# A change to a kernel

A Trainium2 kernel in raw Bass. Each change is traced through the code before it is run; then its result is given, and at the end why.

## The inputs

From the reference program:

~~~python
kernel_name = 'mk_macaron_d1_jaxref_r8_1e8380'
~~~

The reference program's inputs, by name, type and shape:

~~~text
L0_attn_x: float32 [32, 256, 128]
L0_attn_in_w1: float32 [512, 128]
L0_attn_conv_w1: float32 [256, 1, 4]
L0_attn_conv_b1: float32 [256]
L0_attn_xp_w1: float32 [40, 256]
L0_attn_dtp_w1: float32 [256, 8]
L0_attn_dtp_b1: float32 [256]
L0_attn_A_log1: float32 [256, 16]
L0_attn_Dvec1: float32 [256]
L0_attn_out_w1: float32 [128, 256]
L0_attn_in_w2: float32 [512, 128]
L0_attn_conv_w2: float32 [256, 1, 4]
L0_attn_conv_b2: float32 [256]
L0_attn_xp_w2: float32 [40, 256]
L0_attn_dtp_w2: float32 [256, 8]
L0_attn_dtp_b2: float32 [256]
L0_attn_A_log2: float32 [256, 16]
L0_attn_Dvec2: float32 [256]
L0_attn_out_w2: float32 [128, 256]
L0_ffn_gate_w: float32 [8, 128]
L0_ffn_wg: float32 [8, 512, 128]
L0_ffn_wu: float32 [8, 512, 128]
L0_ffn_wd: float32 [8, 128, 512]
~~~

## The kernel

This version passes the check below. Parts that the changes do not touch are left out, as marked.

~~~python
from contextlib import ExitStack
import concourse.bass as bass
from concourse import mybir
F32 = mybir.dt.float32
F32R = mybir.dt.float32r
I32 = mybir.dt.int32
U32 = mybir.dt.uint32
ALU = mybir.AluOpType
ACT = mybir.ActivationFunctionType
AX_X = mybir.AxisListType.X
P = 128
DMA = 16
EPS = 1e-5
DVE_PRE = [f"{s}{r}" for r in (0, 1) for s in ("lo", "delta")]
ACT_PRE = [f"{s}{r}" for r in (0, 1) for s in (
    "xc0_", "xc1_", "z0_", "z1_", "hi", "relu0_", "abs0_", "relu1_", "abs1_", "exp", "ln")]
PE_PRE = [f"{s}{r}" for r in (0, 1) for s in (
# ... lines 18 to 34 stand in the diff
    return (u + whole) * len(POOL_UNITS) + sum(m < part for m in POOL_UNITS)
def on_pool(n):
    return n % NSTATE in POOL_UNITS
def on_turn(n):
    return n % NSTATE in TURNED_UNITS
def turned_before(u, n):
    whole, part = divmod(n, NSTATE)
    return (u + whole) * len(TURNED_UNITS) + sum(m < part for m in TURNED_UNITS)
def vector_before(u, n):
    whole, part = divmod(n, NSTATE)
    mine = [m for m in range(NSTATE) if m not in POOL_UNITS and m not in TURNED_UNITS]
    return (u + whole) * len(mine) + sum(m < part for m in mine)
def decays_before(u, n):
    return u * NSTATE + n - pool_before(u, n)
def spread_lead(n):
    return 1 if on_pool(n - 1) else 2
def done(steps, name, turn):
    return turn * len(steps) + steps.index(name) + 1
def wait(eng, sem, value):
    if isinstance(value, int) and value <= 0:
        return
    eng.wait_ge(sem, value)
def macaron_kernel(nc, x, gateT, wgT, wuT, wdT, inT, xpT, dtpT, chan, outT, ident, tri, e_rank,
                   e_reset, tile_rank, dest, pad, out):
    T, D = x.shape
    L = 256
    NT = T // P
    NP = T // (2 * L)
    E = gateT.shape[1]
    I = wgT.shape[1] // E
    IC = I // P
    DI = inT.shape[2] // 2
    C = DI // P
    NS = 16
# ... lines 69 to 73 left out
    S = 2
    W = S * L
    G = 4
# ... lines 77 to 81 left out
    assert D == P and C == 2 and I == 512 and W == 512 and NG == NP and NG % 2 == 0
    CONV, CB, DTB, DSK, ALOG = 0, 4, 5, 6, 7
    xn_rows = nc.dram_tensor("token_rows", [T, D], F32, kind="Internal").ap()
    rows = nc.dram_tensor("state_rows", [2, 2 * NS, W], F32, kind="Internal").ap()
    yt = nc.dram_tensor("token_outputs", [2 * T + 4 * TP, D], F32, kind="Internal").ap()
    with ExitStack() as ctx:
# ... lines 88 to 91 left out
        X = sb("X", [P, NT, D])
# ... lines 93 to 103 left out
        id_sb = sb("id_sb", [P, P])
# ... lines 105 to 112 left out
        assert 8 * C * W <= 2 * E * I
        unit = [wgu[:, k * C * W:(k + 1) * C * W] for k in range(8)]
# ... lines 115 to 126 left out
        I1 = sb("I1", [P, 2, NT])
# ... lines 128 to 133 left out
        CW = C * W
        BUF = R * (3 * CW + W) + 3 * CW
        buf = sb("buf", [P, BUF])
        PARTS = 2 * TP + 2 * TP + 4 * I + 4 * I
        with nc.sbuf_tensor("parts", [P, PARTS], F32R) as parts:
# ... lines 139 to 141 left out
        def carve(at, n):
            return buf[:, at:at + n]
        xin = carve(0, 4 * HT * D).rearrange("p (b h d) -> p b h d", h=HT, d=D)
        x_hi = parts[:, 0:2 * TP].rearrange("p (b d) -> p b d", d=TP)
        x_lo = parts[:, 2 * TP:4 * TP].rearrange("p (b d) -> p b d", d=TP)
        w_hi = parts[:, 4 * TP:4 * TP + 4 * I].rearrange("p (b w) -> p b w", w=2 * I)
        w_lo = parts[:, 4 * TP + 4 * I:].rearrange("p (b w) -> p b w", w=2 * I)
# ... lines 149 to 154 left out
        COLS, NB, POOL_B = TILES * HT, 8, 6
# ... lines 156 to 175 left out
        duT = wd_sb[:, Y_BUFS * G * 2:, :].rearrange("p (q c) d -> p q (c d)", c=C)
# ... lines 177 to 183 left out
        Cs = carve(2 * R * CW, R * W).rearrange("p (b w) -> p b w", b=R)
        rest = R * (2 * CW + W)
        prod = carve(rest, 2 * CW).rearrange("p (b w) -> p b w", b=2)
        Bs = carve(rest + 2 * CW, 2 * W).rearrange("p (b w) -> p b w", b=2)
        tmp = over[:, R * CW:(R + 1) * CW]
        xnT = carve(rest + 3 * CW, 2 * W).rearrange("p (b s t) -> p b s t", b=2, s=S)
        gat = carve(rest + 4 * CW, CW)
        assert rest + 5 * CW + 2 * KW * DI == BUF and 14256 + TILES * E <= BUF - 2 * KW * DI
        tapW = carve(BUF - 2 * KW * DI, 2 * KW * DI).rearrange("p (r j d) -> p r j d", r=2, j=KW)
# ... lines 193 to 199 stand in the diff
        zs = [unit[1], unit[5]]
        delta = [unit[2], unit[6]]
        du = [unit[3], unit[7]]
        pairs = [ctx.enter_context(nc.psum_tensor(f"bank{2 * i}_{2 * i + 1}", [P, 1024], F32)) for i in range(4)]
        bank = [pairs[i // 2][:, (i % 2) * 512:(i % 2 + 1) * 512] for i in range(8)]
        B_bank = bank[2:4]
        def turned_bank(n, c):
            last = (vector_before(0, n) - 1) % 2
            return B_bank[last if c else 1 - last]
        def half_in(n, b):
            return 1 if b == (vector_before(0, n) - 1) % 2 else 0
        names = """
# ... lines 212 to 214 left out
            gate_spread shift_all_done xn_act lT_pe lT_act lback_pe stats_done dve_norm act_norm xt_pre vareps_done rstd_done xn_done xt_done xnT_done
# ... lines 216 to 218 left out
            experts_done expA_done dtp_zeroed diag_ready taps_spread taps_ready parts_ready skip_done y_opened BT_pe BT_done duT_pe duT_done scaled_done turned0 turned1 gated du_done dve_pre
            act_pre pe_pre vareps_pre rstd_pre shift_pre res_done pe_post negA_done bcB_ready bc_copied bc_stored C_in0 C_in1 C_in2 C_in3 B_in0 B_in1 dA_ready
            dP_ready0 dP_ready1 mul_done pool_mul_done scan_done0 scan_done1 hC_ready y_done""".split()
# ... lines 222 to 224 left out
        def _(sp):
            for dst, src in [(id_sb[:, :], ident), (tri_sb[:, :], tri), (gate_sb[:, :], gateT),
# ... lines 227 to 259 left out
            def store_rows(u, r):
                sp.wait_ge(s["bc_copied"], u + 1)
                sp.dma_start(rows[r, :, :], bc_out[:, :]).then_inc(s["bc_stored"], DMA)
            def fetch_C(u, r, n):
# ... lines 264 to 267 left out
                sp.dma_start(Cs[:, n % R, :], rows[r, NS + n:NS + n + 1, :].broadcast_to([P, W])
                             ).then_inc(s[f"C_in{n % R}"], DMA)
            def fetch_B(u, r, n):
                j = POOL_UNITS.index(n)
                wait(sp, s["pool_mul_done"], pool_before(u, n) - 1)
                sp.dma_start(Bs[:, j % 2, :], rows[r, n:n + 1, :].broadcast_to([P, W])
                             ).then_inc(s[f"B_in{j % 2}"], DMA)
            def pair_rows(p, last):
                for r in range(2):
                    u = p * 2 + r
                    for n in range(NS):
                        if n + FETCH_C < NS:
# ... lines 280 to 287 stand in the diff
                            load_early(MIDDLE + Y_BUFS + p)
# ... lines 289 to 294 stand in the diff
            for p in range(1, NP - 1):
                pair_rows(p, False)
            pair_rows(NP - 1, True)
            sp.wait_ge(s["gated"], 2 * NP)
            sp.dma_start(wg_sb, wgT).then_inc(s["loaded_w"], DMA)
            sp.dma_start(wu_sb, wuT).then_inc(s["loaded_w"], DMA)
            sp.wait_ge(s["scaled_done"], turned_before(2 * NP, 0))
# ... lines 302 to 318 left out
        def _(pool):
# ... lines 320 to 361 left out
            def rstd(p):
                pool.wait_ge(s["dve_norm"], done(DVE_NORM, "aggr", p))
# ... lines 364 to 370 left out
            def product(p, r, n):
                u = p * 2 + r
                j = POOL_UNITS.index(n)
                turn = pool_before(u, n)
                pool.wait_ge(s[f"B_in{j % 2}"], (u * (len(POOL_UNITS) // 2) + j // 2 + 1) * DMA)
                if j >= 2:
                    pool.wait_ge(s["scan_done1"], u * NS + POOL_UNITS[j - 2] + 1)
                else:
                    wait(pool, s["scan_done1"], (u - 1) * NS + POOL_UNITS[j - 2] + 1)
                pool.wait_ge(s["du_done"], u + 1)
                pool.tensor_tensor(prod[:, j % 2, :].rearrange("p (c w) -> p c w", c=C),
                                   du[r].rearrange("p (c w) -> p c w", c=C),
                                   Bs[:, j % 2, :].unsqueeze(1).broadcast_to([P, C, W]),
                                   ALU.mult).then_inc(s["pool_mul_done"], 1)
            def times_C(p, r, n):
# ... lines 386 to 390 left out
                wait(pool, s["y_done"], N + 1 - R)
                pool.tensor_tensor(hC[:, b, :].rearrange("p (c w) -> p c w", c=C),
                                   hs[:, b, :].rearrange("p (c w) -> p c w", c=C),
                                   Cs[:, b, :].unsqueeze(1).broadcast_to([P, C, W]),
                                   ALU.mult).then_inc(s["hC_ready"], 1)
            def pair(p, first, last):
# ... lines 397 to 404 stand in the diff
                            size_times_input(p + r, 1 - r)
            def size_times_input(p, r):
                pool.wait_ge(s["dve_pre"], done(DVE_PRE, f"delta{r}", p))
                pool.tensor_tensor(du[r], delta[r], xc[r], ALU.mult).then_inc(s["du_done"], 1)
            rstd(0)
            size_times_input(0, 0)
            pair(0, True, False)
            for p in range(1, NP - 1):
                pair(p, False, False)
            pair(NP - 1, False, True)
            moe(1)
        @block.vector
        def _(dve):
# ... lines 418 to 427 left out
            V.tensor_copy(sel[0:LOW, :], id_sb[0:LOW, 0:BC])
            chain(V.tensor_copy(sel[LOW:ROWS, :], id_sb[LOW:ROWS, LOW:LOW + BC]))
            iota = bank[5][:, 0:COLS]
            def moe(m):
                if m == 1:
                    dve.wait_ge(s["hC_ready"], 2 * NP * NS)
# ... lines 434 to 437 left out
                def stats(g):
# ... lines 439 to 441 left out
                def moments(j):
                    if m == 0:
                        dve.wait_ge(s[f"loaded_x{j}"], DMA)
                    for g in range(j * NG // 4, (j + 1) * NG // 4):
                        stats(g)
# ... lines 447 to 457 left out
                def normalise(g, rows):
                    for t in range(ACT_TILES, G):
                        ins = V.tensor_scalar(rows[:, t:t + 1, :], X[:, bass.ds(g * G + t, 1), :],
                                              mean[:, bass.ds(g * G + t, 1)], rs[:, bass.ds(g * G + t, 1)],
                                              ALU.subtract, ALU.mult)
                    return ins
                def normalise_for_logits(g):
                    wait(dve, s["xt_done"], m * NG + g - 3)
                    wait(dve, s[f"xn_stored{g % 4}"], (m * NG + g) // 4 * DMA)
                    normalise(g, rowsN[:, g % 4, :, :]).then_inc(s["xn_done"], 1)
                moments(0)
                for j in range(4):
                    if j < 3:
                        moments(j + 1)
                    if m == 1 and j == 0:
                        dve.wait_ge(s["res_done"], 2 * NP)
# ... lines 474 to 489 left out
                for k in range(2):
# ... lines 491 to 495 left out
                    chain(V.tensor_reduce(I1[:, k, :], one.rearrange("p e t -> p t e"), AX_X, ALU.max))
                    chain(V.tensor_tensor(one, rank_sb[:, :].unsqueeze(2).broadcast_to([P, E, NT]),
                                          I1[:, k, :].unsqueeze(1).broadcast_to([P, E, NT]), ALU.is_equal))
# ... lines 499 to 576 left out
                def four(k):
                    for q in range(4):
                        i = k * 4 + q
                        more = not (isinstance(i, int) and i == TILES - 1)
# ... lines 581 to 594 left out
            def combine(m, g, rows):
                for k in range(2):
                    for t in range(G):
                        xt = X[:, bass.ds(g * G + t, 1), :].rearrange("p t d -> p (t d)")
# ... lines 599 to 629 left out
            def layernorm(p):
                wait(dve, s["act_norm"], done(ACT_NORM, "xn", p - 1))
# ... lines 632 to 636 left out
                dve.wait_ge(s["dve_norm"], done(DVE_NORM, "stats", p))
# ... lines 638 to 641 left out
            def split_lo(p, r):
                dve.wait_ge(s["act_pre"], done(ACT_PRE, f"hi{r}", p))
                V.tensor_tensor(BCs[r][LOW:ROWS, :], bank[6][LOW:ROWS, :], BCs[r][LOW:ROWS, :].bitcast(F32),
                                ALU.subtract).then_inc(s["dve_pre"], 1)
            def step_size(p, r):
                dve.wait_ge(s["act_pre"], done(ACT_PRE, f"ln{r}", p))
                V.tensor_tensor(delta[r], delta[r], pairs[3][:, :], ALU.add).then_inc(s["dve_pre"], 1)
            def gate(u, r):
# ... lines 650 to 654 left out
            def product(p, r, n):
                u = p * 2 + r
                N = u * NS + n
                if n == 0:
                    dve.wait_ge(s["du_done"], u + 1)
                dve.wait_ge(s["bcB_ready"], vector_before(u, n) + 1)
                for c in range(C):
                    wait(dve, s[f"scan_done{c}"], N)
                    V.tensor_tensor(bank[c], du[r][:, c * W:(c + 1) * W], B_bank[vector_before(0, n) % 2], ALU.mult).then_inc(s["mul_done"], 1)
            def scan(p, r, n):
# ... lines 665 to 668 left out
                if on_pool(n):
                    turn = pool_before(u, n)
                    dve.wait_ge(s["pool_mul_done"], turn + 1)
                    for c in range(C):
# ... lines 673 to 677 left out
                        ins.then_inc(s[f"scan_done{c}"], 1)
                    return
                dve.wait_ge(s["dA_ready"], decays_before(u, n) + 1)
                for c in range(C):
                    w = slice(c * W, (c + 1) * W)
                    if on_turn(n):
                        dve.wait_ge(s[f"turned{c}"], turned_before(u, n) + 1)
# ... lines 685 to 688 left out
                    V.tensor_tensor_scan(hs[:, b, w], dA[:, b, c, :, :].rearrange("p s t -> p (s t)"),
                                         source, 0.0, ALU.mult, ALU.add).then_inc(s[f"scan_done{c}"], 1)
            def pair(p, first, last):
                for r in range(2):
                    u = p * 2 + r
                    pv, rv = (p, 1) if r == 0 else (p + 1, 0)
                    prep = not (last and r == 1)
# ... lines 696 to 729 left out
            dve.wait_ge(s["hC_ready"], 2 * NP * NS)
            dve.wait_ge(s["res_done"], 2 * NP - 1)
# ... lines 732 to 739 left out
        def _(act):
            A = nc.scalar
            def moe(m):
                def evacuate(g):
                    act.wait_ge(s["xt_done"], m * NG + g + 1)
                    wait(act, s["lT_pe"], m * NG + g - 1)
                    A.activation(xnTr[:, g % 2, :], bank[g % 2], ACT.Copy).then_inc(s["xnT_done"], 1)
                def normalise_rows(g):
# ... lines 748 to 750 left out
                    for t in range(ACT_TILES):
                        at = g * G + t
                        ins = A.activation(rowsN[:, g % 4, t, :], X[:, at, :], ACT.Identity,
                                           bias=shift_all[:, at:at + 1], scale=rs[:, at:at + 1])
                    ins.then_inc(s["xn_act"], 1)
                def copy_logitsT(q):
                    act.wait_ge(s["lT_pe"], (m * 4 + q + 1) * G)
                    wait(act, s["lback_pe"], m * 4 + q - 1)
                    A.activation(logitsT[:, q % 2, :], bank[4 + q % 2], ACT.Copy).then_inc(s["lT_act"], 1)
                def copy_logits(q):
                    act.wait_ge(s["lback_pe"], m * 4 + q + 1)
                    A.activation(LG[:, q * 4 * G:(q + 1) * 4 * G, :].rearrange("p (j t) e -> p j t e", j=4),
                                 bank[6].rearrange("p (t j e) -> p j t e", t=G, j=4)[:, :, :, 0:E],
                                 ACT.Copy).then_inc(s["logits_act"], 1)
                if m == 1:
                    act.wait_ge(s["res_done"], 2 * NP)
# ... lines 767 to 782 left out
                A.activation(SLf[:, 1, :], SLf[:, 0, :], ACT.Exp).then_inc(s["route_act"], 1)
                NBATCH = 2 * NT // NB
                for k in range(NBATCH):
                    act.wait_ge(s["is_col"], m * NBATCH + k + 1)
                    wait(act, s["hot_pe"], m * NBATCH + k - 1)
                    for j in range(POOL_B, NB):
                        ins = A.activation(hot_col[:, k % 2, j, :], is_col[:, k % 2, j, :], ACT.Copy,
                                           scale=dest1[:, k * NB + j:k * NB + j + 1])
                    ins.then_inc(s["hot_act"], 1)
                act.wait_ge(s["experts_done"], m + 1)
                def high_x(i, b):
                    act.wait_ge(s["turned_pe"], m * TILES + i + 1)
                    wait(act, s["up_pe"], 2 * (m * TILES + i) - 2)
                    A.activation(x_hi[:, b, :], bank[6][:, 0:TP], ACT.Copy).then_inc(s["xhi_act"], 1)
                def expert_of(i):
                    return act.value_load(te[0:1, bass.ds(i, 1)], min_val=0, max_val=E - 1)
                def high_w(i, b, e):
                    wait(act, s["up_pe"], 2 * (m * TILES + i) - 2)
                    wait(act, s["wlo_dve"], m * TILES + i - 1)
                    for k, w in ((0, wg_sb), (1, wu_sb)):
                        ins = A.activation(w_hi[:, b, k * I:(k + 1) * I], w[:, bass.ds(e * I, I)], ACT.Copy)
                    ins.then_inc(s["whi_act"], 1)
                def silu(i, h):
# ... lines 806 to 808 left out
                    A.activation(sg[:, h, :], bank[h][:, :], ACT.Silu).then_inc(s["silu_act"], 1)
                def copy_out(i, q, k):
                    act.wait_ge(s["down_pe"], m * TILES + i + 1)
                    wait(act, s[f"st{q}"], (m * (TILES // 4) + k) * HT * DMA)
                    A.activation(yo[:, q, :, :], bank[7][:, 0:HT * D].rearrange("p (h d) -> p h d", h=HT),
                                 ACT.Copy).then_inc(s["yo_act"], 1)
                def four(k):
                    for q in range(4):
                        i = k * 4 + q
                        more = not (isinstance(i, int) and i == TILES - 1)
# ... lines 819 to 823 left out
                        if not (isinstance(i, int) and i == 0):
# ... lines 825 to 836 left out
            A.activation(negA[:, :, :, :], ch[:, :, :, ALOG:ALOG + NS], ACT.Exp).then_inc(s["expA_done"], 1)
            act.wait_ge(s["negA_done"], 1)
            def step(ins):
                ins.then_inc(s["act_pre"], 1)
            def normalise(p):
                act.wait_ge(s["shift_pre"], p + 1)
                wait(act, s["xt_pre"], p)
                for t in range(G):
                    ins = A.activation(xn4[:, t, :], X[:, bass.ds(p * G + t, 1), :].rearrange("p t d -> p (t d)"),
                                       ACT.Identity, bias=shift[:, t:t + 1], scale=rs[:, t:t + 1])
                ins.then_inc(s["act_norm"], 1)
            def skip(u, r):
                if isinstance(u, int) and u == 0:
                    act.wait_ge(s["y_opened"], C)
                wait(act, s["gated"], u)
                act.wait_ge(s["act_pre"], done(ACT_PRE, f"xc1_{r}", u // 2))
                for c in range(C):
                    ins = A.activation(bank[4 + c], xc[r][:, c * W:(c + 1) * W], ACT.Copy,
                                       scale=ch[:, r, c, DSK:DSK + 1])
                ins.then_inc(s["skip_done"], 1)
            def normT(p):
                act.wait_ge(s["xt_pre"], p + 1)
                wait(act, s["pe_pre"], done(PE_PRE, "z1_1", p - 1))
                src = bank[7].rearrange("p (s t) -> p s t", s=S)
                A.activation(xnT[:, 0, :, :], src, ACT.Copy).then_inc(s["act_norm"], 1)
                A.activation(xnT[:, 1, :, ::-1], src, ACT.Copy).then_inc(s["act_norm"], 1)
            def silus(p, r):
                for c in range(C):
                    act.wait_ge(s["pe_pre"], done(PE_PRE, f"conv{c}_{r}", p))
                    step(A.activation(xc[r][:, c * W:(c + 1) * W], bank[6 + c], ACT.Silu, bias=ch[:, r, c, CB:CB + 1]))
                if not isinstance(p, int) or 2 * p + r >= 2:
                    act.wait_ge(s["gated"], 2 * p + r - 1)
                for c in range(C):
                    act.wait_ge(s["pe_pre"], done(PE_PRE, f"z{c}_{r}", p))
                    step(A.activation(zs[r][:, c * W:(c + 1) * W], bank[6 + c], ACT.Silu))
                A.preload_act_table_set("natural_log_exp_and_others")
            def split_hi(p, r):
                act.wait_ge(s["pe_pre"], done(PE_PRE, f"xdbl{r}", p))
                step(A.activation(BCs[r][:, :], bank[6][0:ROWS, :], ACT.Copy))
                wait(act, s["bc_stored"], (p * 2 + r) * DMA)
                A.activation(bc_out[:, :], bank[6][0:BC, :], ACT.Copy).then_inc(s["bc_copied"], 1)
            def softplus_parts(p, r):
                for c, bk in ((0, bank[6]), (1, bank[7])):
                    act.wait_ge(s["pe_pre"], done(PE_PRE, f"dt{c}_{r}", p))
                    step(A.activation(delta[r][:, c * W:(c + 1) * W], bk[:, :], ACT.Relu,
                                      bias=ch[:, r, c, DTB:DTB + 1]))
                    step(A.activation(tmp[:, c * W:(c + 1) * W], bk[:, :], ACT.Abs,
                                      bias=ch[:, r, c, DTB:DTB + 1]))
            def log1pexp(p, r):
                act.wait_ge(s["act_pre"], done(ACT_PRE, f"abs1_{r}", p))
                step(A.activation(tmp, tmp, ACT.Exp, scale=-1.0))
                act.wait_ge(s["act_pre"], done(ACT_PRE, f"exp{r}", p))
                step(A.activation(pairs[3][:, :], tmp, ACT.Ln, bias=1.0))
            def residual(u, p):
                act.wait_ge(s["pe_post"], u + 1)
                A.activation(X[:, p * G:(p + 1) * G, :], bank[7].rearrange("p (t d) -> p t d", t=G),
                             ACT.Copy).then_inc(s["res_done"], 1)
            def decay(p, r, n):
                u = p * 2 + r
                wait(act, s["scan_done1"], u * NS + n + 1 - R)
                if n == 0:
                    act.wait_ge(s["dve_pre"], done(DVE_PRE, f"delta{r}", p))
                for c in range(C):
                    ins = A.activation(dA[:, n % R, c, :, 1:],
                                       delta[r][:, c * W:(c + 1) * W].rearrange("p (s t) -> p s t", s=S)[:, :, 1:],
                                       ACT.Exp, scale=negA[:, r, c, n:n + 1])
                ins.then_inc(s["dA_ready"], 1)
            def decay_to_bank(p, r, n):
                u = p * 2 + r
                for c in range(C):
                    act.wait_ge(s[f"scan_done{c}"], u * NS + n - 1)
                    A.activation(bank[c], delta[r][:, c * W:(c + 1) * W], ACT.Exp,
# ... lines 909 to 938 stand in the diff
                        elif prep:
# ... lines 940 to 975 stand in the diff
            pair(NP - 1, False, True)
            residual(2 * NP - 1, NP - 1)
            act.wait_ge(s["res_done"], 2 * NP)
            moe(1)
        @block.tensor
        def _(pe):
            M = nc.tensor
            pe.wait_ge(s["loaded_s"], 7 * DMA)
            pe.wait_ge(s["consts"], 2)
            def moe(m):
                def turn(g):
# ... lines 987 to 989 left out
                    for t in range(G):
                        ins = M.transpose(bank[g % 2][:, t * P:(t + 1) * P], rowsN[:, g % 4, t, :], id_sb[:, :])
                    ins.then_inc(s["xt_done"], 1)
                def logits(g):
# ... lines 994 to 997 left out
                    M.matmul(bank[4 + q % 2], gate_pad[:, j, :], xnTr[:, g % 2, :],
                             start=(j == 0), stop=(j == 3)).then_inc(s["lT_pe"], 1)
                def turn_logits(q):
                    pe.wait_ge(s["lT_act"], m * 4 + q + 1)
                    wait(pe, s["logits_act"], m * 4 + q)
                    for t in range(G):
                        ins = M.transpose(bank[6][:, t * P:(t + 1) * P], logitsT[:, q % 2, t * P:(t + 1) * P], id_sb[:, :])
# ... lines 1005 to 1015 left out
                M.matmul(bank[5][:, 0:P], ones_sb[:, :], tri_sb[:, :], start=True, stop=True)
                M.matmul(bank[5][:, P:COLS], ones_sb[:, :], tri_sb[:, 0:COLS - P], start=True, stop=False)
                M.matmul(bank[5][:, P:COLS], ones_sb[:, :], ones_sb[:, 0:COLS - P], start=False,
# ... lines 1019 to 1021 left out
                M.matmul(bank[6][:, 0:E * NT], tri_sb[:, :], flat, start=True, stop=True).then_inc(s["route_pe"], 1)
                M.matmul(bank[7][:, 0:E * NT], ones_sb[:, :], flat, start=True, stop=True).then_inc(s["route_pe"], 1)
                NBATCH = 2 * NT // NB
                for k in range(NBATCH):
# ... lines 1026 to 1028 left out
                    for j in range(NB):
                        ins = M.matmul(bank[4][:, 0:COLS], hot_part[:, k % 2, j, :], hot_col[:, k % 2, j, :],
# ... lines 1031 to 1034 left out
                def turn_slots(i, q, k):
                    pe.wait_ge(s[f"xin{q}"], (m * (TILES // 4) + k + 1) * HT * DMA)
                    wait(pe, s["xlo_dve"], m * TILES + i)
                    for h in range(HT):
                        ins = M.transpose(bank[6][:, h * P:(h + 1) * P], xin[:, q, h, 0:D], id_sb[:, :])
                    ins.then_inc(s["turned_pe"], 1)
                def product(bk, b, at):
                    for c in range(2):
                        cols = slice(at + c * P, at + (c + 1) * P)
                        for j, (w, xx) in enumerate(((w_hi, x_hi), (w_hi, x_lo), (w_lo, x_hi))):
                            ins = M.matmul(bk[:, c * TP:(c + 1) * TP], w[:, b, cols],
                                           xx[:, b, :], start=(j == 0), stop=(j == 2))
                    return ins
                def gate(i, b, h):
# ... lines 1049 to 1053 left out
                    product(bank[h], b, h * 2 * P).then_inc(s["gate_pe"], 1)
                def up(i, b, h):
                    wait(pe, s["hid_dve"], 2 * (m * TILES + i) + h - 1)
                    product(bank[2 + h], b, I + h * 2 * P).then_inc(s["up_pe"], 1)
                def down(i, b, q):
                    pe.wait_ge(s["hid_dve"], 2 * (m * TILES + i) + 2)
                    wait(pe, s["yo_act"], m * TILES + i)
                    for h in range(HT):
                        for c in range(IC):
                            ins = M.matmul(bank[7][:, h * D:(h + 1) * D],
# ... lines 1064 to 1066 left out
                def four(k):
                    for q in range(4):
                        i = k * 4 + q
                        if not (isinstance(i, int) and i == TILES - 1):
                            turn_slots(i + 1, (q + 1) % 4, k + 1 if q == 3 else k)
                        gate(i, q % 2, 0)
                        up(i, q % 2, 0)
                        if not (isinstance(i, int) and i == 0):
                            down(i - 1, (q - 1) % 2, (q - 1) % 4)
                        gate(i, q % 2, 1)
# ... lines 1077 to 1079 left out
                with pe.Fori(1, TILES // 4 - 1) as k:
                    four(k)
                four(TILES // 4 - 1)
                down(TILES - 1, 1, 3)
            moe(0)
            pe.wait_ge(s["yo_act"], TILES)
            pe.wait_ge(s["loaded_m"], 6 * DMA)
# ... lines 1087 to 1103 stand in the diff
                    ins = M.matmul(acc[:, :, j:], tapW[:, r, KW - 1 - j, c * P:(c + 1) * P], xnT[:, r, :, 0:L - j],
                                   start=(j == 0), stop=(j == KW - 1), skip_group_check=True)
                if half == 1:
                    ins.then_inc(s["pe_pre"], 1)
            def project_z(p, r):
                for c in range(C):
                    pe.wait_ge(s["act_pre"], done(ACT_PRE, f"xc{c}_{r}", p))
                    M.matmul(bank[6 + c], in_sb[:, r, DI + c * P:DI + (c + 1) * P],
                             xnT[:, r, :, :].rearrange("p s t -> p (s t)"),
                             start=True, stop=True).then_inc(s["pe_pre"], 1)
            def project_x(p, r):
                pe.wait_ge(s["act_pre"], done(ACT_PRE, f"z0_{r}", p))
                for c in range(C):
                    ins = M.matmul(bank[6][0:ROWS, :], xp_sb[:, r, c, :], xc[r][:, c * W:(c + 1) * W],
                                   start=(c == 0), stop=(c == C - 1))
                ins.then_inc(s["pe_pre"], 1)
            def project_dt(p, r):
                pe.wait_ge(s["dve_pre"], done(DVE_PRE, f"lo{r}", p))
                pe.wait_ge(s["bc_copied"], p * 2 + r + 1)
                pe.wait_ge(s["act_pre"], done(ACT_PRE, f"z1_{r}", p))
                wait(pe, s["res_done"], 2 * p + r - 1)
                for c, bk in ((0, bank[6]), (1, bank[7])):
                    for k in range(2):
                        ins = M.matmul(bk[:, :], dtp_parts[k][:, r, c * P:(c + 1) * P], BCs[r][:, :],
                                       start=(k == 0), stop=(k == 1))
                    ins.then_inc(s["pe_pre"], 1)
# ... lines 1130 to 1135 stand in the diff
                        M.matmul(bank[7][:, t * D:(t + 1) * D], gat[:, c * W + t * P:c * W + (t + 1) * P],
                                 out_sb[:, r, c, :], start=(c == 0), stop=False)
                    ins = M.matmul(bank[7][:, t * D:(t + 1) * D], id_sb[:, :], X[:, (u // 2) * G + t, :],
                                   start=False, stop=True)
                ins.then_inc(s["pe_post"], 1)
            def spread(p, r, n):
                turn = vector_before(p * 2 + r, n)
                if n == 0:
                    pe.wait_ge(s["dve_pre"], done(DVE_PRE, f"lo{r}", p))
                wait(pe, s["mul_done"], 2 * (turn - 1))
                b = vector_before(0, n) % 2
                last = max((m for m in TURNED_UNITS if m < n), default=TURNED_UNITS[-1] - NS)
# ... lines 1148 to 1173 stand in the diff
                        ins = M.transpose(turned_bank(n, c)[:, q * P:(q + 1) * P],
                                          scaled[:, TURNED_UNITS.index(n) % 2, q, c * P:(c + 1) * P], id_sb[:, :])
                    ins.then_inc(s[f"turned{c}"], 1)
            def sum_states(p, r, n):
                N = p * 2 * NS + r * NS + n
                if n == 0:
                    pe.wait_ge(s["skip_done"], p * 2 + r + 1)
                pe.wait_ge(s["hC_ready"], N + 1)
                for c in range(C):
                    ins = M.matmul(bank[4 + c], id_sb[:, :], hC[:, n % R, c * W:(c + 1) * W],
                                   start=False, stop=(n == NS - 1), skip_group_check=True)
                ins.then_inc(s["y_done"], 1)
            def sums(p, r, n, first):
                if n >= SUM_LAG:
                    sum_states(p, r, n - SUM_LAG)
                elif not (first and r == 0):
                    sum_states(p if r else p - 1, 1 - r, n - SUM_LAG + NS)
            def pair(p, first, last):
                for r in range(2):
                    u = p * 2 + r
                    pv, rv = (p, 1) if r == 0 else (p + 1, 0)
                    prep = not (last and r == 1)
                    for n in range(NS):
                        if on_turn(n + 1):
                            turn_back(p, r, n + 1)
                        for m in (n + 1, n + 2):
                            if not on_pool(m) and not on_turn(m) and m - spread_lead(m) == n:
                                if m < NS:
# ... lines 1202 to 1212 stand in the diff
                                project_x(pv, rv)
                            if n == PE_AT["dt"]:
                                project_dt(pv, rv)
                        if n == PE_AT["out"] and not (first and r == 0):
                            project_out(u - 1, 1 - r, lambda: pe.wait_ge(
# ... lines 1218 to 1229 stand in the diff
                         start=True, stop=True).then_inc(s["taps_spread"], 1)
            for c in range(C):
                M.matmul(bank[4 + c].rearrange("p (j d) -> p j d", j=G), ones_sb[:, :], id_sb[:, :].unsqueeze(1).broadcast_to([P, G, P]),
                         start=True, stop=True).then_inc(s["y_opened"], 1)
            pe.wait_ge(s["taps_ready"], 1)
            turn_norm(0)
            for k in range(2 * C):
                convolve(0, 0, k // 2, k % 2)
# ... lines 1238 to 1248 stand in the diff
            pair(NP - 1, False, True)
            for n in range(NS - SUM_LAG, NS):
                sum_states(NP - 1, 1, n)
            project_out(2 * NP - 1, 1, lambda: pe.wait_ge(
                s["res_done"], 2 * NP - 1))
            pe.wait_ge(s["res_done"], 2 * NP)
            moe(1)
def kernel(**inputs):
# ... lines 1257 to 1261 left out
    T, D = x.shape[0] * x.shape[1], x.shape[2]
    wg, wu, wd = a["ffn_wg"], a["ffn_wu"], a["ffn_wd"]
    E, I, _ = wg.shape
    NT, IC = T // P, I // P
    NS, RK = a["attn_A_log1"].shape[1], a["attn_dtp_w1"].shape[1]
    DI = a["attn_A_log1"].shape[0]
    C = DI // P
# ... lines 1269 to 1311 left out
~~~

## The check

Each version is built for the chip and then run in the instruction-level simulator with its race detector on. The run must end, and the outputs must be finite and agree with the reference within bounds. A version can fail by a data race, a semaphore race, a deadlock, NaN or inf, wrong values, a read of memory that it has not written, or a refusal by the build. The simulator fills memory that was never written with NaN and refuses most reads of bytes that still belong to an earlier tile.

## Change 1, to the kernel above

~~~diff
--- before.py
+++ after.py
@@ -18,17 +18,19 @@
     "conv0_", "conv1_", "z0_", "z1_", "xdbl", "dt0_", "dt1_")]
 DVE_NORM = ["stats", "aggr"]
 ACT_NORM = ["xn", "xnT", "xnTrev"]
-DVE_AT = {"gate": 2, "stats": 5, "sum": 5, "lo": 8, "size": 12}
-POOL_AT = {"rstd": 7, "du": 12}
-ACT_AT = {"duT": 0, "skip": 3, "silus": 5, "hi": 7, "res": 8, "parts": 10, "ln": 11, "xn": 12, "BT": 14, "xnT": 14}
-PE_AT = {"conv": 0, "z": 5, "xdbl": 6, "out": 7, "dt": 9, "xt": 13, "BT": 13, "duT": 15}
+DVE_AT = {"stats": 0, "gate": 2, "sum": 5, "lo": 8, "size": 12}
+POOL_AT = {"rstd": 0, "du": 12}
+ACT_AT = {"duT0": 15, "duT1": 0, "xn": 2, "skip": 3, "silus": 4, "xnT": 6, "hi": 7, "res": 8, "BT": 9, "parts": 10, "ln": 11}
+PE_AT = {"duT1": 0, "z": 4, "xt": 5, "xdbl": 6, "out": 7, "dt": 9, "BT": 9, "duT0": 15}
+CONV0_AT, CONV1_AT = {14: 0, 0: 1}, {1: 0, 2: 1}
 SP_AT = {"rows": 9}
 EARLY, MIDDLE, Y_BUFS = 9, 12, 3
 NSTATE = 16
-POOL_UNITS = (5, 9, 12, 15)
-TURNED_UNITS = (4, 8, 11, 14)
-SCALE_AT = {2: 4, 6: 8, 9: 11, 12: 14}
-MUL_LEAD, FETCH_C, FETCH_B, DECAY_LEAD, SUM_LAG = 3, 3, 5, 3, 2
+POOL_UNITS = (4, 9, 12, 15)
+TURNED_UNITS = (3, 8, 11, 14)
+SCALE_AT = {1: 3, 6: 8, 9: 11, 12: 14}
+MUL_AT = {1: 4, 6: 9, 9: 12, 11: 15}
+FETCH_C, FETCH_B, DECAY_LEAD, SUM_LAG = 3, 7, 3, 2
 ACT_TILES = 2
 def pool_before(u, n):
     whole, part = divmod(n, NSTATE)
@@ -193,7 +195,7 @@
         tap_diag = carve(BUF - 2 * KW * DI, 2 * KW * DI).rearrange("p (k j d) -> p k j d", k=2 * C, j=KW)
         BCs = [sb(f"BCs{r}", [ROWS, W], F32R) for r in (0, 1)]
         bc_out = sb("bc_out", [BC, W])
-        BT = I1[:, 0, :].rearrange("p (q n) -> p q n", n=NS)
+        BT = I1[:, :, :].rearrange("p r (q n) -> p r q n", n=NS)
         assert G * NS == NT
         scaled = sb("scaled", [P, 2, G, C * P])
         xc = [unit[0], unit[4]]
@@ -280,8 +282,11 @@
                             fetch_C(u, r, n + FETCH_C)
                         elif not (last and r == 1):
                             fetch_C(u + 1, 1 - r, n + FETCH_C - NS)
-                        if n + FETCH_B < NS and on_pool(n + FETCH_B):
-                            fetch_B(u, r, n + FETCH_B)
+                        if on_pool(n + FETCH_B):
+                            if n + FETCH_B < NS:
+                                fetch_B(u, r, n + FETCH_B)
+                            elif not (last and r == 1):
+                                fetch_B(u + 1, 1 - r, n + FETCH_B - NS)
                         if n == SP_AT["rows"] and not (last and r == 1):
                             store_rows(u + 1, 1 - r)
                         if r == 1 and n == SP_AT["rows"] and MIDDLE + Y_BUFS + p < NG:
@@ -289,6 +294,7 @@
             store_rows(0, 0)
             for n in range(FETCH_C):
                 fetch_C(0, 0, n)
+            fetch_B(0, 0, POOL_UNITS[0])
             for g in range(MIDDLE, MIDDLE + Y_BUFS):
                 load_early(g)
             pair_rows(0, False)
@@ -397,8 +403,8 @@
                 for r in range(2):
                     for n in range(NS):
                         times_C(p, r, n)
-                        if n + MUL_LEAD < NS and on_pool(n + MUL_LEAD):
-                            product(p, r, n + MUL_LEAD)
+                        if n in MUL_AT:
+                            product(p, r, MUL_AT[n])
                         if r == 0 and not last and n == POOL_AT["rstd"]:
                             rstd(p + 1)
                         if n == POOL_AT["du"] and not (last and r == 1):
@@ -909,30 +915,39 @@
                                  scale=negA[:, r, c, n:n + 1]).then_inc(s[f"dP_ready{c}"], 1)
             def columns_of_B(u):
                 act.wait_ge(s["BT_pe"], u + 1)
-                A.activation(BT[:, :, :], bank[6][:, 0:G * NS].rearrange("p (q n) -> p q n", n=NS),
+                A.activation(BT[:, u % 2, :, :], bank[3][:, 0:G * NS].rearrange("p (q n) -> p q n", n=NS),
                              ACT.Copy).then_inc(s["BT_done"], 1)
-            def copy_duT(u):
-                act.wait_ge(s["duT_pe"], u + 1)
-                for k in range(2):
-                    ins = A.activation(duT[:, 2 * k:2 * k + 2, :], bank[6 + k].rearrange("p (q d) -> p q d", q=2), ACT.Copy)
-                ins.then_inc(s["duT_done"], 1)
+            def copy_duT(u, k):
+                act.wait_ge(s["duT_pe"], 2 * u + k + 1)
+                if k == 0:
+                    wait(act, s["scaled_done"], turned_before(u, 0))
+                A.activation(duT[:, 2 * k:2 * k + 2, :], bank[7].rearrange("p (q d) -> p q d", q=2),
+                             ACT.Copy).then_inc(s["duT_done"], 1)
             def scale_by_B(u, n):
                 act.wait_ge(s["BT_done"], u + 1)
-                act.wait_ge(s["duT_done"], u + 1)
+                act.wait_ge(s["duT_done"], 2 * u + 2)
                 wait(act, s["turned1"], turned_before(u, n) - 1)
                 for q in range(G):
                     ins = A.activation(scaled[:, TURNED_UNITS.index(n) % 2, q, :], duT[:, q, :], ACT.Copy,
-                                       scale=BT[:, q, n:n + 1])
+                                       scale=BT[:, u % 2, q, n:n + 1])
                 ins.then_inc(s["scaled_done"], 1)
             def pair(p, first, last):
                 for r in range(2):
                     pv, rv = (p, 1) if r == 0 else (p + 1, 0)
                     prep = not (last and r == 1)
                     for n in range(NS):
-                        if n == ACT_AT["duT"]:
-                            copy_duT(p * 2 + r)
+                        if n == ACT_AT["duT1"]:
+                            copy_duT(p * 2 + r, 1)
                         if n + 1 < NS and on_pool(n + 1):
                             decay_to_bank(p, r, n + 1)
+                        if n == ACT_AT["skip"]:
+                            skip(p * 2 + r, r)
+                        if prep and n == ACT_AT["silus"]:
+                            silus(pv, rv)
+                        if prep and n == ACT_AT["BT"]:
+                            columns_of_B(2 * pv + rv)
+                        if r == 0 and not last and n == ACT_AT["xnT"]:
+                            normT(p + 1)
                         if n + DECAY_LEAD < NS:
                             if not on_pool(n + DECAY_LEAD):
                                 decay(p, r, n + DECAY_LEAD)
@@ -940,36 +955,30 @@
                             decay(pv, rv, n + DECAY_LEAD - NS)
                         if n in SCALE_AT:
                             scale_by_B(p * 2 + r, SCALE_AT[n])
-                        if n == ACT_AT["skip"]:
-                            skip(p * 2 + r, r)
                         if n == ACT_AT["res"] and not (first and r == 0):
                             residual(p * 2 + r - 1, p - 1 if r == 0 else p)
                         if not prep:
                             continue
-                        if n == ACT_AT["silus"]:
-                            silus(pv, rv)
                         if n == ACT_AT["hi"]:
                             split_hi(pv, rv)
                         if n == ACT_AT["parts"]:
                             softplus_parts(pv, rv)
                         if n == ACT_AT["ln"]:
                             log1pexp(pv, rv)
-                        if n == ACT_AT["BT"]:
-                            columns_of_B(2 * pv + rv)
-                        if r == 0 and not last:
-                            if n == ACT_AT["xn"]:
-                                normalise(p + 1)
-                            if n == ACT_AT["xnT"]:
-                                normT(p + 1)
+                        if n == ACT_AT["duT0"]:
+                            copy_duT(2 * pv + rv, 0)
+                        if r == 0 and not last and n == ACT_AT["xn"]:
+                            normalise(p + 1)
             normalise(0)
             normT(0)
             silus(0, 0)
             split_hi(0, 0)
+            columns_of_B(0)
             softplus_parts(0, 0)
             log1pexp(0, 0)
             for n in range(DECAY_LEAD):
                 decay(0, 0, n)
-            columns_of_B(0)
+            copy_duT(0, 0)
             pair(0, True, False)
             for p in range(1, NP - 1):
                 pair(p, False, False)
@@ -1087,17 +1096,18 @@
             def turn_norm(p):
                 pe.wait_ge(s["act_norm"], done(ACT_NORM, "xn", p))
                 if not (isinstance(p, int) and p == 0):
-                    pe.wait_ge(s["dve_pre"], done(DVE_PRE, "delta1", p - 1))
+                    pe.wait_ge(s["act_pre"], done(ACT_PRE, "z1_1", p - 1))
                 for t in range(G):
                     ins = M.transpose(bank[7][:, t * P:(t + 1) * P], xn4[:, t, :], id_sb[:, :])
                 ins.then_inc(s["xt_pre"], 1)
             def convolve(p, r, c, half):
                 if half == 0:
-                    wait(pe, s["duT_done"], 2 * p + r)
                     pe.wait_ge(s["act_norm"], done(ACT_NORM, "xnTrev", p))
-                    if r == 1:
+                    if c == 1:
+                        wait(pe, s["duT_done"], 2 * (2 * p + r))
+                    elif r == 1:
                         pe.wait_ge(s["dve_pre"], done(DVE_PRE, "delta0", p))
-                    elif not (isinstance(p, int) and p == 0):
+                    elif p:
                         pe.wait_ge(s["dve_pre"], done(DVE_PRE, "delta1", p - 1))
                 acc = bank[6 + c].rearrange("p (s t) -> p s t", s=S)
                 for j in (2 * half, 2 * half + 1):
@@ -1130,6 +1140,7 @@
             def project_out(u, r, after):
                 pe.wait_ge(s["gated"], u + 1)
                 wait(pe, s["res_done"], u)
+                pe.wait_ge(s["act_norm"], done(ACT_NORM, "xnTrev", min(u // 2 + 1, NP - 1)))
                 after()
                 for t in range(G):
                     for c in range(C):
@@ -1148,26 +1159,29 @@
                 wait(pe, s[f"scan_done{half_in(last % NS, b)}"], (p * 2 + r) * NS + last + 1)
                 M.matmul(B_bank[vector_before(0, n) % 2], sel[:, n:n + 1].broadcast_to([ROWS, P]), BCs[r][:, :],
                          start=True, stop=True).then_inc(s["bcB_ready"], 1)
-            def turn_B(p, r):
-                pe.wait_ge(s["bc_copied"], 2 * p + r + 1)
-                pe.wait_ge(s["dve_pre"], done(DVE_PRE, f"delta{r}", p))
+            def turn_B(u):
+                pe.wait_ge(s["bc_copied"], u + 1)
+                if u:
+                    pe.wait_ge(s["scan_done0"], (u - 1) * NS + TURNED_UNITS[1] + 1)
                 for q in range(G):
-                    ins = M.transpose(bank[6][:, q * NS:(q + 1) * NS], bc_out[0:NS, q * P:(q + 1) * P], id_sb[0:NS, 0:NS])
+                    ins = M.transpose(bank[3][:, q * NS:(q + 1) * NS], bc_out[0:NS, q * P:(q + 1) * P], id_sb[0:NS, 0:NS])
                 ins.then_inc(s["BT_pe"], 1)
-            def turn_du(p, r):
-                pe.wait_ge(s["du_done"], 2 * p + r + 1)
-                pe.wait_ge(s["BT_done"], 2 * p + r + 1)
-                pe.wait_ge(s["act_norm"], done(ACT_NORM, "xnTrev", min(p + r, NP - 1)))
-                for q in range(G):
+            def turn_du(u, r, k):
+                pe.wait_ge(s["du_done"], u + 1)
+                if k:
+                    pe.wait_ge(s["duT_done"], 2 * u + 1)
+                for q in (2 * k, 2 * k + 1):
                     for c in range(C):
                         at = (q % 2) * C * P + c * P
-                        ins = M.transpose(bank[6 + q // 2][:, at:at + P], du[r][:, c * W + q * P:c * W + (q + 1) * P], id_sb[:, :])
+                        ins = M.transpose(bank[7][:, at:at + P], du[r][:, c * W + q * P:c * W + (q + 1) * P], id_sb[:, :])
                 ins.then_inc(s["duT_pe"], 1)
             def turn_back(p, r, n):
                 u = p * 2 + r
                 pe.wait_ge(s["scaled_done"], turned_before(u, n) + 1)
                 last = max((m for m in TURNED_UNITS if m < n), default=TURNED_UNITS[-1] - NS)
                 wait(pe, s["scan_done1"], u * NS + last + 1)
+                if n == TURNED_UNITS[2] and u + 1 < 2 * NP:
+                    pe.wait_ge(s["BT_done"], u + 2)
                 for c in range(C):
                     wait(pe, s["mul_done"], 2 * (vector_before(u, n) - 1 + c))
                     for q in range(G):
@@ -1202,11 +1216,21 @@
                                     spread(p, r, m)
                                 elif prep:
                                     spread(pv, rv, m - NS)
+                        if prep and n == PE_AT["BT"]:
+                            turn_B(u + 1)
+                        if n == PE_AT["duT1"]:
+                            turn_du(u, r, 1)
+                        if prep and n == PE_AT["duT0"]:
+                            turn_du(u + 1, rv, 0)
                         if n != SUM_LAG:
                             sums(p, r, n, first)
+                        if n in CONV0_AT:
+                            v = u + 1 + (n > NS // 2)
+                            if v < 2 * NP:
+                                convolve(v // 2, v % 2, 0, CONV0_AT[n])
                         if prep:
-                            if 0 <= n - PE_AT["conv"] < 2 * C:
-                                convolve(pv, rv, (n - PE_AT["conv"]) // 2, (n - PE_AT["conv"]) % 2)
+                            if n in CONV1_AT:
+                                convolve(pv, rv, 1, CONV1_AT[n])
                             if n == PE_AT["z"]:
                                 project_z(pv, rv)
                             if n == PE_AT["xdbl"]:
@@ -1218,12 +1242,8 @@
                                 s["act_pre"], done(ACT_PRE, f"z1_{rv}", pv)) if prep else None)
                         if n == PE_AT["xt"] and r == 0 and not last:
                             turn_norm(p + 1)
-                        if n == PE_AT["BT"] and prep:
-                            turn_B(pv, rv)
                         if n == SUM_LAG:
                             sums(p, r, n, first)
-                        if n == PE_AT["duT"] and prep:
-                            turn_du(pv, rv)
             pe.wait_ge(s["diag_ready"], 1)
             for k in range(2 * C):
                 M.matmul(bank[k], ones_sb[:, :], tap_diag[:, k, :, :].rearrange("p j d -> p (j d)"),
@@ -1238,11 +1258,13 @@
             project_z(0, 0)
             project_x(0, 0)
             pe.wait_ge(s["parts_ready"], 1)
+            turn_B(0)
             project_dt(0, 0)
+            pe.wait_ge(s["BT_done"], 1)
             for n in range(2):
                 spread(0, 0, n)
-            turn_B(0, 0)
-            turn_du(0, 0)
+            turn_du(0, 0, 0)
+            convolve(0, 1, 0, 0)
             pair(0, True, False)
             for p in range(1, NP - 1):
                 pair(p, False, False)
~~~

### Trace

1. Hunks in order.
- Schedules: stats, rstd, xn, xnT, silus and xt move. PE's "conv" becomes `CONV0_AT`/`CONV1_AT`, and duT splits into two parts. Pool units become (4,9,12,15) and turned units (3,8,11,14). `MUL_AT` replaces `MUL_LEAD`, and `FETCH_B` is 7.
- `BT` spans both halves of `I1`.
- SP: `fetch_B` crosses into the next unit, with one extra fetch in the prologue.
- Pool: `product` is issued by `MUL_AT`.
- ACT: `columns_of_B` reads bank 3. `copy_duT(u,k)` reads bank 7 only, with `duT_done` counting 2 per u. skip, silus, BT and xnT move ahead of the decays.
- PE `turn_norm`, `convolve`, `project_out`: changed waits on `act_pre`, `duT_done` and `act_norm`.
- PE `turn_B(u)` writes bank 3 behind a `scan_done0` wait. `turn_du(u,r,k)` writes bank 7. `turn_back` gets a `BT_done` wait.
- PE loop order and prologue change.

2. Unit tables. Vector units are 0,1,2,5,6,7,10,13, with `vector_before(0,n)` = 0..7. Spread banks: 0→2, 1→3, 2→2, 5→3, 6→2, 7→3, 10→2, 13→3. For `turned_bank`, `last = (vector_before(0,n)-1) % 2`: n=3 has vb 3, last 0, so c0→bank 3 and c1→bank 2. n=8 has vb 6, last 1, so c0→bank 2 and c1→bank 3. n=11 has vb 7, so c0→bank 3 and c1→bank 2. n=14 has vb 8, so c0→bank 2 and c1→bank 3.

3. SP fetches. Fetches of units 9, 12 and 15 go out at n=2, 5 and 8. The fetch of unit 4 for u+1 goes out at n=13, since 20 % 16 = 4. Is slot 0 free then? The wait is `pool_before(u+1,4)-1` = 4(u+1)-1, which covers the unit 12 product, the last reader of slot 0. The last turn is excluded by `not (last and r == 1)`. `fetch_C` for unit 0 of u+1 is issued just before it; its row-store wait is in left-out lines 264–267.

4. Pool products. `MUL_AT[1]=4` waits on `scan_done1` for unit 12 of u-1 (`POOL_UNITS[-2]`), the previous reader of prod slot 0. At n=9, product 12 waits for scan 4; at n=11, product 15 waits for scan 9. Pool reaches n=11 only through its own earlier `times_C`, so no cycle appears.

5. Prologue progress. PE runs project_x, then `turn_B(0)` (`bc_copied` ≥ 1, which ACT gives in `split_hi(0,0)`), then `project_dt`. ACT runs `columns_of_B(0)` before `softplus_parts`, so `BT_done` reaches 1 and PE passes its wait before spread 1 writes bank 3. `turn_du(0,0,0)` then gives `duT_pe` 1, and ACT's `copy_duT(0,0)` gives `duT_done` 1. PE's `turn_du(0,0,1)` needs `2*u+1` = 1, and ACT's k=1 copy at n=0 needs `duT_pe` 2. No deadlock there.

6. Convolutions. conv0 half 0 for v=1 is in the prologue, half 1 at n=0, conv1 at n=1 and 2. So `pe_pre` rises in the `PE_PRE` order. The c=1 start waits `duT_done` ≥ 2(u+1), so bank 7 has been copied. At u=0, n=14, v=2 needs xnTrev of pair 1: `turn_norm(1)` is at PE n=5, `normT(1)` at ACT n=6. normT's own wait, z1_1 of pair 0, is met at PE n=4. That v=2 conv also needs delta1 of pair 0, made at DVE n=12. Orderly. At the last turn v = 2*NP is suppressed.

7. Bank 7 chain: z1 → `act_pre` z1_1 → turn_norm → normT → project_out, which now waits for xnTrev of `min(u//2+1, NP-1)`. For project_out(0) that is pair 1, finished at ACT n=6 of u=0. project_dt waits `res_done`. `turn_du` k=0 waits `du_done`, which follows delta, and that step read pairs[3]. Closed.

8. Bank 3 after the transposes. `turn_B(u+1)` runs at PE n=9 and spread 13 writes bank 3 later. turn_back(11), at n=10, has c0 in bank 3 and waits `BT_done` ≥ u+2. ACT issues that at its n=9, with no dependence on turned 11. Spread 13 follows on PE. The reader is protected on this side.

9. Bank 3 before the transposes. The last data put there is turned unit 8 of the current turn, half c=1, by `M.transpose(turned_bank(n, c)...)` at PE n=7. Vector reads it in `scan(8)`, c=1, after `turned1`; the source assignment is in lines 685–688, but step 2's map, `turned{c}` and `half_in` fix the bank. `half_in(8,1)` returns 1, so the release of bank 3 is `scan_done1`. `turn_B` waits
`pe.wait_ge(s["scan_done0"], (u - 1) * NS + TURNED_UNITS[1] + 1)`.
For the call with u=1 that is `scan_done0` ≥ 9, half 0 of unit 8, whose data sit in bank 2. Half 1 is the next scan in Vector's c loop.

10. Could another wait imply `scan_done1` ≥ 9? PE's spread(10), just ahead at n=9, writes bank 2 and waits `scan_done{half_in(8,0)}` = `scan_done0` ≥ 9, plus `mul_done` ≥ 10. sums at n=8 needs `hC_ready` for unit 6 only; sums at n=9 is issued after `turn_B`. project_dt, with its wait on lo, comes later too. `bc_copied` ≥ 2 comes from ACT n=7. With R=4 (four C_in semaphores), ACT's strongest scan wait by then is decay(10): `scan_done1` ≥ 7, units 0–6. `decay_to_bank(9)`, at ACT n=8, follows `split_hi` and itself asks only for 8. Rows stores and `gated` concern earlier turns. Nothing orders scan(8) c=1 before the transposes.

11. Consequence: PE writes bank 3 columns 0..63 over all partitions while Vector may be reading the 512 columns of unit 8's half 1. The Trainium skill's PSUM page says a TensorE write and a VectorE read on one bank and quadrant at once is a collision and corrupts the read. The pair recurs on each turn with prep, from u=1 as argument.

12. Contrast: turn_back(8) guards c=1 with `mul_done` ≥ 12, so unit 7's product is out of bank 3; the hole is only the scan.

13. `BT[:, u % 2]`: columns_of_B(u+1) at ACT n=9 precedes scale_by_B(u,11) and (u,14), which read the other half. Reuse two turns later follows on the same engine, after `BT_pe`, which lies behind later transposes. duT k=0 for u+1 waits `scaled_done` 4(u+1), so all scales have finished. Both close.

14. Weighing: no deadlock and no illegal operand was found. The first fault is the unordered PE write and Vector read of bank 3 at unit 9 of the first turn, from waiting on the half that lives in bank 2. The forecast is a data race report on bank 3.

Verdict before the run: it fails with a data race (chance of passing: 5 in 100).

### Result

The version failed with a data race.

~~~text
PsumBankConflict: PSUM bank conflict (core 0): PE WRITE(bank2_3) and the earlier DVE READ(bank2_3) both use PSUM bank 3, partitions 0-31, and nothing orders them: the earlier instruction is DVE instruction #807 and engine PE is only synchronized with DVE instructions through #806.
Prior Instruction I-8087 : DVE TensorScalarPtr wait:S[turned1]>=2 out=[dt.float32@buf_set+512:[[17408, 128], [1, 512]]] in=[dt.float32@over_set+512:[[5120, 128], [1, 512]], 0, dt.float32@bank2_3_set+512:[[1024, 128], [1, 512]]] op0=AluOpType.mult reverse0=False op1=AluOpType.add reverse1=False apply_transpose=False is_tensor_scalar_addr=False is_scalar_tensor_tensor=True is_tensor_tensor_scan=True negate_second_output=False  update:S[scan_done1]++1
Current Instruction I-20794 :  PE Matmult wait:S[scan_done0]>=9 out=[dt.float32@bank2_3_set+512:[[1024, 128], [1, 16]]] in=[dt.float32@id_sb_set:[[128, 16], [1, 16]], dt.float32@bc_out_set:[[512, 16], [1, 128]]] start_tensor_calc=True stop_tensor_calc=True is_transpose=True tile_size=(32, 128) tile_position=(0, 0) 
~~~

## Trying a fix

Step 9 found this fault. The message's DVE #807, waiting `turned1` >= 2 and updating `scan_done1`, is half 1 of unit 8 in bank 3. The PE transpose waits `scan_done0` >= 9, which is half 0, #806. The repair must wait for half 1; other printed releases do.

~~~diff
--- before.py
+++ after.py
@@ -1163,5 +1163,5 @@
                 pe.wait_ge(s["bc_copied"], u + 1)
                 if u:
-                    pe.wait_ge(s["scan_done0"], (u - 1) * NS + TURNED_UNITS[1] + 1)
+                    pe.wait_ge(s["scan_done1"], (u - 1) * NS + TURNED_UNITS[1] + 1)
                 for q in range(G):
                     ins = M.transpose(bank[3][:, q * NS:(q + 1) * NS], bc_out[0:NS, q * P:(q + 1) * P], id_sb[0:NS, 0:NS])
~~~

`scan_done1` >= 9 is raised by the very read that the message names, so the transposes follow it. Its inputs, `turned1` from PE n=7 and the decay from ACT n=5, precede `turn_B`, so no cycle arises. The hidden risk is bank 7: `project_out` waits for an old `xnTrev` on even turns, but `turn_back` of unit 8 already waits for an ACT step after `normT`. Left-out lines keep some doubt. Chance of passing: 84 in 100.

The patched version passed the check.

The run confirms that waiting on `scan_done1` clears the race and brings no deadlock; the patched version was not run on a chip. It cures the fault, and the transposes give up only their overlap with that read. `half_in(TURNED_UNITS[1], 1)` would follow the unit table. `project_out` could name pair 2 itself in the third turn, where order now rests on unit 8's scaling.

## Why change 1 failed

The rule that decides the case is in the Trainium skill's PSUM page: TensorE must not write a PSUM bank and quadrant while Vector reads it. A bank is therefore released only by a wait on its own last reader, or on something ordered after that reader.

Before the change, B was transposed into `bank[6]` behind the `delta{r}` wait, away from the turned halves.

A chip could be harmed too: the page measures this pair, when the two accesses overlap, as `PSUM_COLLISION`, with wrong data read.

The trace in hindsight. Steps 9 and 10 decided it, and they hold: the message bears out the semaphore, the bank and both engines.

Step 7 is thin: it tried only `project_out(0)`. For `project_out(1)`, called at n=7 of u=2, the wait names pair 1, while `normT(2)` reads bank 7. `turn_back` of unit 8 comes first on PE and waits for `scaled_done`, which ACT issues after `normT` at n=6. That orders the two through ACT. The patched version keeps the wait on pair 1 and passed, which agrees with this reading.

Step 10 took R=4 from the four C_in names, and steps 3 and 9 touch left-out lines. The message settles the scan's source for step 9.

To carry over. When a transpose or matmul is moved to a PSUM bank that holds alternating halves of another result, work out which half lies in that bank at that unit and wait on the completion of that half's last reader, or on something ordered after it. A wait on the scan issued just before does not release the bank.
